# A change to a kernel

A Trainium2 kernel in raw Bass. Each change is traced through the code before it is run; then its result is given, and at the end why.

## The inputs

From the reference program:

~~~python
kernel_name = 'mk_pixart_resid_d1_seqx_r4_12a65c'
~~~

The reference program's inputs, by name, type and shape:

~~~text
x: float32 [16, 256, 512]
ctx_2048: float32 [16, 256, 512]
itok_B_779_1933: int32 [16]
L0_ffn_Wg: float32 [512, 8]
L0_ffn_w1: float32 [8, 512, 2048]
L0_ffn_w2: float32 [8, 2048, 512]
~~~

## The kernel

This version passes the check below. Parts that the changes do not touch are left out, as marked.

~~~python
from contextlib import ExitStack
import concourse.bass as bass
import numpy as np
from concourse import mybir
F32 = mybir.dt.float32
F32R = mybir.dt.float32r
I32 = mybir.dt.int32
U32 = mybir.dt.uint32
ALU = mybir.AluOpType
ACT = mybir.ActivationFunctionType
AX = mybir.AxisListType.X
P = 128
B, CH, D = 16, 256, 512
HEADS = 8
HD = CH // HEADS
HPG = P // HD
G = B * CH // P
S = B * CH
NC4 = D // P
E, TOPK, FF = 8, 2, 2048
# ... lines 21 to 23 left out
NF = FF // P
ROW = 528
# ... lines 26 to 28 left out
STACK = 3 * HD
COPIES = 6
MROWS = 2 * HPG
# ... lines 32 to 37 left out
HP = P // 2
# ... lines 39 to 41 left out
RING = 6
FILLS = CAP // P
LW = 16
KR = 5
def live(g):
    return 0 <= g < G
def pair_in(s):
    return s % 2 == 1 and 0 <= (s - 7) // 2 < B
def late(s):
    return s >= G
def disp_tile(disp, n):
    return disp.rearrange("(e n p) w -> e n p w", e=E, p=P)[n // 2, TB * (n % 2):TB * (n % 2) + TB].rearrange(
        "n p w -> p n w")
def bank_turns():
    s_turn, t_turn = {}, {}
    for s in range(SLOTS):
        for c in range(NC4):
            for i in range(HPG):
                if live(s):
# ... lines 61 to 68 stand in the diff
                    t_turn["vt", s - 1] = len(t_turn) + 1
                if i == 1 and c == 3 and (live(s - 5) or pair_in(s)):
                    s_turn["lp", s] = len(s_turn) + 1
                if i == 1 and c == 1 and live(s - 4):
                    s_turn["r", s - 4] = len(s_turn) + 1
    s_turn["total"] = len(s_turn) + 1
    return s_turn, t_turn
def attention_and_dispatch(nc, x_rows, ctx_rows, klen, wg, out_rows, disp, totals, fill, spare,
                           w1, w2, raw, raw_ld, xin, xin_ld):
    s_turn, t_turn = bank_turns()
    with ExitStack() as stack:
        def sb(name, shape, dt=F32):
            return stack.enter_context(nc.sbuf_tensor(name, shape, dt))
        def sem(name):
            return stack.enter_context(nc.semaphore(name))
        def sems(name, n):
            return [sem(f"{name}{i}") for i in range(n)]
        ident = sb("ident", [P, P])
# ... lines 87 to 89 left out
        klen_i = sb("klen_i", [P, B], I32)
        klen_f = sb("klen_f", [P, B])
        sharp = sb("sharp", [P, B])
        nhalf = sb("nhalf", [P, 1])
        tok_i = sb("tok_i", [P, G], I32)
        tok = sb("tok", [P, G])
        e_i = sb("e_i", [P, E], I32)
        e_f = sb("e_f", [P, E])
        e_row0 = sb("e_row0", [P, E])
        e_cap = sb("e_cap", [P, E])
        spare_i = sb("spare_i", [P, E, FILLS], I32)
        spare_0 = sb("spare_0", [P, E, FILLS])
        spare_f = sb("spare_f", [P, E, FILLS])
        spare_over = sb("spare_over", [P, E, FILLS])
        totals_f = sb("totals_f", [P, E])
        xt = [sb(f"xt{i}", [P, D]) for i in range(4)]
        xres = [sb(f"xres{i}", [P, D]) for i in range(4)]
        ct = [sb(f"ct{i}", [P, D]) for i in range(4)]
# ... lines 108 to 114 stand in the diff
        qlo = [sb(f"qlo{i}", [P, D], F32R) for i in range(2)]
        khi = [sb(f"khi{i}", [P, D], F32R) for i in range(2)]
        klo = [sb(f"klo{i}", [P, D], F32R) for i in range(2)]
# ... lines 118 to 124 stand in the diff
        r_wide = sb("r_wide", [HPG * LW, D // LW])
        r_hl = [sb(f"r_hl{i}", [HPG * LW, 2, D // LW], F32R) for i in range(2)]
        r_rows = [sb(f"r_rows{i}", [MROWS, D], F32R) for i in range(2)]
        to_dims = sb("to_dims", [MROWS, P], F32R)
        dims = sb("dims", [HPG, P])
        x1 = [sb(f"x1_{i}", [P, D]) for i in range(2)]
        st2 = [sb(f"st2_{i}", [P, 12]) for i in range(2)]
        xrow = sb("xrow", [P, RING, ROW])
        x2t = sb("x2t", [P, D])
        lg = [sb(f"lg{i}", [P, 2, E]) for i in range(2)]
        lmax = sb("lmax", [P, 2])
        lexp = sb("lexp", [P, 2, E])
        zsum = sb("zsum", [P, 2])
        zinv = sb("zinv", [P, 2])
        pr = sb("pr", [P, 2, E])
        top = sb("top", [P, 2, 8])
        topi = sb("topi", [P, 2, 8], U32)
        hot = sb("hot", [P, 2, TOPK, E])
        picked = sb("picked", [P, 2, E])
        before = [sb(f"before{i}", [P, 2, E]) for i in range(2)]
        over = sb("over", [P, 2, E])
        place = sb("place", [P, 2, E])
        chosen = sb("chosen", [P, 2, TOPK, E])
        rowf = sb("rowf", [P, 2, TOPK])
        rowd = [sb(f"rowd{i}", [P, 2 * TOPK], I32) for i in range(2)]
        zeros = sb("zeros", [P, 2 * TOPK], I32)
        rowi = [sb(f"rowi{i}", [P, 2 * TOPK], I32) for i in range(2)]
        ps_s = [stack.enter_context(nc.psum_tensor(f"ps_s{i}", [P, D], F32)) for i in range(3)]
        ps_t = [stack.enter_context(nc.psum_tensor(f"ps_t{i}", [P, D], F32)) for i in range(3)]
        ps_o = stack.enter_context(nc.psum_tensor("ps_o", [P, D], F32))
        ps_l = stack.enter_context(nc.psum_tensor("ps_l", [P, D], F32))
        klen_ld = sem("klen_ld"); wg_ld = sem("wg_ld")
        zeroed = sem("zeroed")
# ... lines 158 to 165 stand in the diff
        c_ld = sems("c_ld", 4)
        stack_ld = sems("stack_ld", KR)
        mrow_ld = sems("mrow_ld", KR)
        x1_st = sems("x1_st", 2)
        row_st = sems("row_st", RING)
        stat1 = sem("stat1"); var1 = sem("var1"); veps1 = sem("veps1"); rstd1 = sem("rstd1")
        rs1 = sem("rs1"); q_ready = sem("q_ready")
        qhi_ready = sem("qhi_ready"); khi_ready = sem("khi_ready")
# ... lines 174 to 180 stand in the diff
        dims_made = sem("dims_made"); dims_st = sem("dims_st"); x1_ready = sem("x1_ready")
        stat2 = sem("stat2"); var2 = sem("var2"); veps2 = sem("veps2"); rstd2 = sem("rstd2")
        x2_ready = sem("x2_ready"); zeros_ready = sem("zeros_ready")
        lg_saved = sem("lg_saved")
        total_ready = sem("total_ready"); spare_ready = sem("spare_ready")
        rt = {n: sem("rt_" + n) for n in (
            "lmax", "lexp", "zsum", "zinv", "pr", "top", "topi", "hot", "picked", "start", "before", "counted",
            "over", "place", "chosen", "rowf", "rowd", "rowi", "gate")}
        def by_dim(rows, g):
            return rows[g * P:g * P + P, :].rearrange("(h d) l -> d h l", h=HPG)
        def turns(g, ring):
            return g // ring + 1
        block = stack.enter_context(nc.Block())
        @block.sync
        def _(sp):
# ... lines 196 to 205 stand in the diff
                        sp.wait_ge(q_ready, g - 3)
                    sp.dma_start(xt[g % 4][:], by_dim(x_rows, g)).then_inc(x_ld[g % 4], 16)
                    if g >= 4:
                        sp.wait_ge(t_done, t_turn["vt", g - 4])
                        sp.wait_ge(klo_ready, g - 3)
                    sp.dma_start(ct[g % 4][:], by_dim(ctx_rows, g)).then_inc(c_ld[g % 4], 16)
                if s == -3:
                    sp.dma_start(klen_i[:], klen.rearrange("(a b) -> a b", a=1).to_broadcast([P, B])
                                 ).then_inc(klen_ld, 16)
                    sp.dma_start(wg_sb[:], wg.rearrange("(c p) e -> p c e", p=P)).then_inc(wg_ld, 16)
                if live(s - 3):
                    g = s - 3
                    if g >= 4:
                        sp.wait_ge(x1_ready, g - 3)
                    sp.dma_start(xres[g % 4][:], x_rows[g * P:g * P + P, :]).then_inc(res_ld[g % 4], 16)
                if late(s) and live(s - 3):
                    g = s - 3
                    sp.wait_ge(l_saved, g + 1)
                    if g >= 2:
                        sp.wait_ge(r_whole, g - 1)
                    sp.dma_start(l_wide[g % 2][:], l_sb[g % 2][0:P:HD, :].rearrange("h (c q) -> h c q", c=LW)
# ... lines 227 to 230 left out
                    for part in range(2):
                        sp.dma_start(r_rows[g % 2][HPG * part:HPG * part + HPG, :].bitcast(F32
                                     ).rearrange("h (c q) -> h c q", c=LW),
                                     r_hl[g % 2][:, part, :].bitcast(F32)).then_inc(r_ld[g % 2], 16)
# ... lines 235 to 241 left out
                if live(s + 2):
                    g = s + 2
                    if g >= KR:
                        sp.wait_ge(t_done, t_turn["t", g - KR, NC4 - 1, HPG - 1])
                    sp.wait_ge(khi_ready, g + 1)
                    sp.wait_ge(klo_ready, g + 1)
                    for to, k in ((0, khi), (1, klo), (2, khi)):
                        sp.dma_start(kst[g % KR][HD * to:HD * to + HD].bitcast(F32), k[g % 2][:].bitcast(F32)
                                     ).then_inc(stack_ld[g % KR], 16)
                    sp.wait_ge(qhi_ready, g + 1)
                    sp.wait_ge(qlo_ready, g + 1)
                    for to, q in ((0, qhi), (1, qhi), (2, qlo)):
                        sp.dma_start(qst[g % KR][HD * to:HD * to + HD].bitcast(F32), q[g % 2][:].bitcast(F32)
                                     ).then_inc(stack_ld[g % KR], 16)
            for n in range(2):
                sp.wait_ge(x1_st[n], 16 * (G // 2))
            for r in range(RING):
                sp.wait_ge(row_st[r], turns(G - 1 - (G - 1 - r) % RING, RING) * (16 * TOPK))
            sp.dma_start(xin[:].bitcast(F32), disp_tile(disp, 0)).then_inc(xin_ld, 16)
        @block.gpsimd
        def _(pool):
            nc.gpsimd.memset(nhalf[:], -0.5).then_inc(pool_const, 1)
            nc.gpsimd.memset(zeros[:], 0).then_inc(zeros_ready, 1)
            nc.gpsimd.memset(ident[:], 0.0).then_inc(zeroed, 1)
            nc.gpsimd.memset(ones[:], 1.0).then_inc(zeroed, 1)
            nc.gpsimd.iota(tok_i[:], [[P, G]], base=0, channel_multiplier=1).then_inc(pool_const, 1)
            nc.gpsimd.iota(e_i[:], [[1, E]], base=0, channel_multiplier=0).then_inc(pool_const, 1)
            nc.gpsimd.iota(spare_i[:], [[CAP, E], [P, FILLS]], base=0, channel_multiplier=1).then_inc(pool_const, 1)
            pool.wait_ge(zeroed, 2)
            nc.gpsimd.affine_select(out=ident[:], in_=ident[:], compare_op=ALU.not_equal, fill=1.0, base=0,
                                    pattern=[[-1, P]], channel_multiplier=1).then_inc(pool_const, 1)
            nc.gpsimd.affine_select(out=earlier[:], in_=ones[:], compare_op=ALU.is_gt, fill=0.0, base=0,
                                    pattern=[[1, P]], channel_multiplier=-1).then_inc(pool_const, 1)
            pool.wait_ge(pool_const, 6)
            pool.wait_ge(zeros_ready, 1)
            def residual(g):
                pool.wait_ge(s_free, s_turn["r", g])
                pool.wait_ge(res_ld[g % 4], 16 * turns(g, 4))
                if g >= 2:
                    pool.wait_ge(x1_st[g % 2], 16 * turns(g - 2, 2))
# ... lines 282 to 284 left out
            def dispatch(i):
                pool.wait_ge(rt["rowd"], i + 1)
                pool.wait_ge(rt["gate"], i + 1)
                if i >= 2:
                    for g in (2 * i - 4, 2 * i - 3):
                        pool.wait_ge(row_st[g % RING], turns(g, RING) * (16 * TOPK))
# ... lines 291 to 295 left out
                    for k in range(TOPK):
                        r = (2 * i + half) % RING
                        nc.gpsimd.indirect_dma_start(
                            out=disp[:, :], in_=xrow[:, r, :], in_offset=None,
                            out_offset=bass.IndirectOffsetOnAxis(
                                ap=rowi[i % 2][:, TOPK * half + k:TOPK * half + k + 1].bitcast(U32), axis=0),
                            bounds_check=E * CAP - 1, oob_is_err=False).then_inc(row_st[r], 16)
            def root2(g):
                pool.wait_ge(var2, g + 1)
                nc.gpsimd.tensor_scalar(st2[g % 2][:, 8:9], st2[g % 2][:, 7:8], EPS, None, ALU.add
                                        ).then_inc(veps2, 1)
                pool.wait_ge(veps2, g + 1)
                nc.gpsimd.tensor_tensor(st2[g % 2][:, 9:10], st2[g % 2][:, 8:9], nhalf[:], ALU.pow
                                        ).then_inc(rstd2, 1)
            for s in range(-2, SLOTS):
                if s == 0:
                    nc.gpsimd.memset(dims[:], 0.0).then_inc(dims_made, 1)
                    pool.wait_ge(dims_made, 1)
# ... lines 314 to 327 stand in the diff
                    nc.gpsimd.tensor_scalar(st1[g % 2][:, 8:9], st1[g % 2][:, 7:8], EPS, None, ALU.add
                                            ).then_inc(veps1, 1)
                    pool.wait_ge(veps1, g + 1)
                    nc.gpsimd.tensor_tensor(st1[g % 2][:, 9:10], st1[g % 2][:, 8:9], nhalf[:], ALU.pow
# ... lines 332 to 338 stand in the diff
                    g = s + 2
                    if g >= 2:
                        pool.wait_ge(stack_ld[(g - 2) % KR], turns(g - 2, KR) * (16 * COPIES))
                    pool.wait_ge(khi_ready, g + 1)
                    nc.gpsimd.tensor_tensor(klo[g % 2][:], ct[g % 4][:], khi[g % 2][:].bitcast(F32), ALU.subtract
                                            ).then_inc(klo_ready, 1)
                if live(s - 4) and not late(s):
                    residual(s - 4)
                if pair_in(s - 1):
                    dispatch((s - 8) // 2)
                if live(s - 4) and late(s):
                    residual(s - 4)
                    root2(s - 4)
                if live(s + 2):
                    g = s + 2
                    pool.wait_ge(qhi_ready, g + 1)
                    nc.gpsimd.tensor_tensor(qlo[g % 2][:], qf[:], qhi[g % 2][:].bitcast(F32), ALU.subtract
                                            ).then_inc(qlo_ready, 1)
                if live(s - 4) and not late(s):
                    root2(s - 4)
# ... lines 359 to 370 stand in the diff
        def _(act):
            disp_rows = disp.rearrange("(n p) w -> n p w", p=P)
            def keys_high(g):
                if g >= 2:
                    act.wait_ge(stack_ld[(g - 2) % KR], turns(g - 2, KR) * (16 * COPIES))
                act.wait_ge(c_ld[g % 4], 16 * turns(g, 4))
                nc.scalar.activation(khi[g % 2][:], ct[g % 4][:], ACT.Copy).then_inc(khi_ready, 1)
            for s in range(-2, SLOTS):
                for c in range(NC4):
# ... lines 380 to 386 stand in the diff
                            n = 4 * (s - 2) + c
                            act.wait_ge(t_done, t_turn["t", s - 2, c, i])
                            if i == 0 and n >= 3:
# ... lines 390 to 402 stand in the diff
                            act.wait_ge(t_done, k)
                            if g >= 1:
                                act.wait_ge(s_done, s_turn["lp", s - 1])
                            nc.scalar.activation(x2t[:], ps_t[(k - 1) % 3][:], ACT.Copy).then_inc(t_free, 1)
                        if i == 1 and c == 2 and live(s - 1):
                            g = s - 1
                            k = t_turn["vt", g]
                            act.wait_ge(t_done, k)
                            if g >= 4:
                                act.wait_ge(pv_done, 4 * (g - 3))
                            nc.scalar.activation(vt[g % 4][:].rearrange("p c (h d) -> p c d h", h=HPG),
                                                 ps_t[(k - 1) % 3][:].rearrange("p (c d h) -> p c d h", c=NC4, h=HPG),
                                                 ACT.Copy).then_inc(t_free, 1)
                        if (c, i) == (3, 0) and live(s - 3) and not late(s):
                            g = s - 3
                            act.wait_ge(r_ready, g + 1)
                            if g >= 2:
                                act.wait_ge(s_done, s_turn["r", g - 2])
                            for part in range(2):
                                act.dma_start(r_rows[g % 2][HPG * part:HPG * part + HPG, :].bitcast(F32
                                              ).rearrange("h (c q) -> h c q", c=LW),
                                              r_hl[g % 2][:, part, :].bitcast(F32)).then_inc(r_ld[g % 2], 16)
# ... lines 425 to 432 left out
                    if c == 0 and live(s - 3) and not late(s):
                        g = s - 3
                        act.wait_ge(pv_done, 4 * (g + 1))
                        if g >= 2:
                            act.wait_ge(x1_ready, g - 1)
                        nc.scalar.activation(o_sb[g % 2][:], ps_o[:], ACT.Copy).then_inc(o_saved, 1)
                        if g >= 2:
                            act.wait_ge(l_ld[g % 2], 16 * turns(g - 2, 2))
                        nc.scalar.activation(l_sb[g % 2][:], ps_l[:], ACT.Copy).then_inc(l_saved, 1)
                        act.wait_ge(l_saved, g + 1)
                        if g >= 2:
                            act.wait_ge(r_whole, g - 1)
                        act.dma_start(l_wide[g % 2][:], l_sb[g % 2][0:P:HD, :].rearrange("h (c q) -> h c q", c=LW)
                                      ).then_inc(l_ld[g % 2], 16)
                    if c == 1 and s >= 0 and live(s + 2):
                        keys_high(s + 2)
                    if live(s + 2) and c == (1 if s < 0 else 3):
                        g = s + 2
# ... lines 451 to 466 stand in the diff
        def _(dve):
            def bcast(ap, shape):
                return ap.unsqueeze(len(shape) - 1).to_broadcast(shape)
            def q_stats(g):
                dve.wait_ge(x_ld[g % 4], 16 * turns(g, 4))
                if g >= 2:
                    dve.wait_ge(rs1, g - 1)
                nc.vector.bn_stats(st1[g % 2][:, 0:6], xt[g % 4][:]).then_inc(stat1, 1)
            def q_var(g):
                dve.wait_ge(stat1, g + 1)
                nc.vector.bn_aggr(st1[g % 2][:, 6:8], st1[g % 2][:, 0:6]).then_inc(var1, 1)
            def q_scaled(g):
                dve.wait_ge(rs1, g + 1)
                if g >= 1:
                    dve.wait_ge(qlo_ready, g)
                nc.vector.tensor_scalar(qf[:], xt[g % 4][:], st1[g % 2][:, 6:7], st1[g % 2][:, 10:11],
                                        ALU.subtract, ALU.mult).then_inc(q_ready, 1)
            def x_scaled(g):
                dve.wait_ge(rstd2, g + 1)
                if g >= RING:
                    dve.wait_ge(row_st[g % RING], turns(g - RING, RING) * (16 * TOPK))
# ... lines 488 to 494 stand in the diff
                    for i in range(2):
# ... lines 496 to 512 stand in the diff
                    q_var(s + 2)
# ... lines 514 to 520 stand in the diff
                    for i in range(HPG):
                        if live(s):
                            k = s_turn["s", s, c, i]
                            dve.wait_ge(s_done, k)
                            if c == 0 and i == 0 and s >= 2:
                                dve.wait_ge(nmax_ready, s - 1)
                            nc.vector.tensor_reduce(nmax[s % 2][:, i, c:c + 1], ps_s[(k - 1) % 3][:], AX, ALU.max,
                                                    negate=True).then_inc(s_free, 1)
                        if (c, i) == (0, 0) and pair_in(s):
                            n = (s - 7) // 2 + 1
                            dve.wait_ge(lg_saved, s - 5)
                            if n >= 2:
                                dve.wait_ge(rt["lexp"], 2 * n - 2)
                            nc.vector.tensor_reduce(lmax[:], lg[(n - 1) % 2][:], AX, ALU.max, negate=True
                                                    ).then_inc(rt["lmax"], 1)
                        if (c, i) == (0, 1) and live(s - 5) and late(s):
                            x_scaled(s - 5)
                        if (c, i) == (0, 1) and pair_in(s - 1):
                            n = (s - 8) // 2 + 1
                            dve.wait_ge(rt["place"], n)
                            nc.vector.tensor_tensor(chosen[:], hot[:],
                                                    place[:].unsqueeze(2).to_broadcast([P, 2, TOPK, E]), ALU.mult
# ... lines 543 to 550 left out
                                dve.wait_ge(rt["rowi"], n - 2)
                            nc.vector.tensor_copy(rowd[(n - 1) % 2][:], rowf[:].rearrange("p h k -> p (h k)")
                                                  ).then_inc(rt["rowd"], 1)
                        if (c, i) == (3, 0) and live(s - 4):
                            g = s - 4
                            dve.wait_ge(x1_ready, g + 1)
                            nc.vector.bn_stats(st2[g % 2][:, 0:6], x1[g % 2][:]).then_inc(stat2, 1)
                        if (c, i) == (3, 1) and live(s - 4):
                            g = s - 4
                            dve.wait_ge(stat2, g + 1)
                            nc.vector.bn_aggr(st2[g % 2][:, 6:8], st2[g % 2][:, 0:6]).then_inc(var2, 1)
                        if (c, i) == (0, 3) and live(s - 5) and not late(s):
                            x_scaled(s - 5)
                        if (c, i) == (0, 3) and live(s - 3) and late(s):
                            g = s - 3
                            dve.wait_ge(pv_done, 4 * (g + 1))
                            dve.wait_ge(x1_ready, g - 1)
                            dve.wait_ge(o_saved, g)
                            dve.wait_ge(l_saved, g)
# ... lines 570 to 575 stand in the diff
                            n = (s - 7) // 2 + 1
                            dve.wait_ge(rt["lexp"], 2 * n)
                            nc.vector.reduce_sum(zsum[:], lexp[:], AX).then_inc(rt["zsum"], 1)
                            dve.wait_ge(rt["zsum"], n)
                            nc.vector.reciprocal(zinv[:], zsum[:]).then_inc(rt["zinv"], 1)
                        if (c, i) == (1, 1) and pair_in(s):
                            n = (s - 7) // 2 + 1
                            dve.wait_ge(rt["zinv"], n)
                            nc.vector.tensor_tensor(pr[:], lexp[:], bcast(zinv[:], [P, 2, E]), ALU.mult
                                                    ).then_inc(rt["pr"], 1)
                            dve.wait_ge(rt["pr"], n)
                            for h in range(2):
                                nc.vector.max(top[:, h, :], pr[:, h, :]).then_inc(rt["top"], 1)
                            g = s - 7
                            nc.vector.tensor_scalar(xrow[:, g % RING:g % RING + 2, IDCOL].bitcast(I32),
                                                    tok[:, g:g + 2], 1.0, None, ALU.mult)
                        if (c, i) == (1, 0) and live(s + 2):
                            q_var(s + 2)
                        if (c, i) == (2, 2) and live(s - 3):
                            g = s - 3
                            dve.wait_ge(l_ld[g % 2], 16 * turns(g, 2))
# ... lines 597 to 600 left out
                            if g >= 2:
                                dve.wait_ge(r_ld[g % 2], 32 * turns(g - 2, 2))
# ... lines 603 to 611 left out
                        if (c, i) == (1, 3) and pair_in(s):
                            n = (s - 7) // 2 + 1
                            dve.wait_ge(rt["topi"], n * 2)
                            nc.vector.tensor_tensor(hot[:],
                                                    e_f[:].unsqueeze(1).unsqueeze(1).to_broadcast([P, 2, TOPK, E]),
                                                    topi[:, :, 0:TOPK].unsqueeze(3).to_broadcast([P, 2, TOPK, E]),
# ... lines 618 to 636 left out
                        if (c, i) == (3, 1) and live(s - 5):
# ... lines 638 to 640 left out
                            done = nc.vector.tensor_copy(lg[g // 2 % 2][:, g % 2, :], ps_s[(k - 1) % 3][:, 0:E])
                            done.then_inc(lg_saved, 1)
                        if (c, i) == (3, 1) and pair_in(s):
# ... lines 644 to 647 left out
                            nc.vector.tensor_tensor(over[:], pos, e_cap[:].unsqueeze(1).to_broadcast([P, 2, E]), ALU.is_ge
# ... lines 649 to 665 left out
                        if (c, i) == (3, 3) and live(s):
                            dve.wait_ge(s_free, s_turn["s", s, 3, 3])
                            dve.sem_inc(nmax_done, 1)
# ... lines 669 to 686 left out
        def _(pe):
# ... lines 688 to 691 left out
            def t_bank(k):
                if k > 3:
                    pe.wait_ge(t_free, k - 3)
                return ps_t[(k - 1) % 3]
            def weighted(g, c):
                n = 4 * g + c
                pe.wait_ge(t_free, t_turn["t", g, c, HPG - 1])
                if c == 0:
                    pe.wait_ge(t_free, t_turn["vt", g])
# ... lines 701 to 703 left out
                for h in range(HPG):
                    hd = slice(HD * h, HD * h + HD)
                    nc.tensor.matmul(ps_o[hd, :], vt[g % 4][:, c, hd], probs[n % 3][:, h, :],
                                     start=(c == 0), stop=(c == NC4 - 1))
                for h in range(HPG):
                    hd = slice(HD * h, HD * h + HD)
                    done = nc.tensor.matmul(ps_l[hd, :], ones[:, 0:HD], probs[n % 3][:, h, :],
                                            start=(c == 0), stop=(c == NC4 - 1))
                done.then_inc(pv_done, 1)
            pe.wait_ge(pool_const, 6)
            for s in range(SLOTS):
                for c in range(NC4):
                    for i in range(HPG):
                        cols = slice(P * i, P * i + P)
                        if live(s):
                            if c == 0 and i == 0:
                                pe.wait_ge(stack_ld[s % KR], turns(s, KR) * (16 * COPIES))
                            bank = s_bank(s_turn["s", s, c, i])
                            nc.tensor.matmul(bank[:], qst[s % KR][0:STACK, c, cols], kst[s % KR][0:STACK, c, :],
                                             start=True, stop=True).then_inc(s_done, 1)
                        if live(s - 2):
# ... lines 725 to 743 stand in the diff
                            bank = t_bank(t_turn["x2t", g])
                            for q in range(NC4):
                                done = nc.tensor.transpose(bank[:, P * q:P * q + P], xrow[:, g % RING, P * q:P * q + P],
                                                           ident[:])
                            done.then_inc(t_done, 1)
                        if i == 1 and c == 2 and live(s - 1):
                            g = s - 1
                            pe.wait_ge(c_ld[g % 4], 16 * turns(g, 4))
                            bank = t_bank(t_turn["vt", g])
                            for q in range(NC4):
                                done = nc.tensor.transpose(bank[:, P * q:P * q + P], ct[g % 4][:, P * q:P * q + P], ident[:])
                            done.then_inc(t_done, 1)
                        if i == 1 and c == 3 and (live(s - 5) or pair_in(s)):
                            bank = s_bank(s_turn["lp", s])
                            if pair_in(s):
                                n = (s - 7) // 2 + 1
                                pe.wait_ge(rt["before"], n)
                                pos = bank[:, 2 * E:4 * E]
                                nc.tensor.matmul(pos, earlier[:], picked[:].rearrange("p h e -> p (h e)"),
                                                 start=True, stop=False)
                                done = nc.tensor.matmul(pos, ones[:], before[(n - 1) % 2][:].rearrange("p h e -> p (h e)"),
                                                        start=False, stop=True)
                            if live(s - 5):
                                pe.wait_ge(t_free, t_turn["x2t", s - 5])
                                if s == 5:
                                    pe.wait_ge(wg_ld, 16)
                                for q in range(NC4):
                                    done = nc.tensor.matmul(bank[:, 0:E], x2t[:, P * q:P * q + P], wg_sb[:, q, :],
                                                            start=(q == 0), stop=(q == NC4 - 1))
                            done.then_inc(s_done, 1)
                        if i == 1 and c == 1 and live(s - 4):
                            g = s - 4
                            pe.wait_ge(r_ld[g % 2], 32 * turns(g, 2))
                            if g == 0:
                                pe.wait_ge(dims_st, 32)
                            bank = s_bank(s_turn["r", g])
                            nc.tensor.matmul(bank[:], to_dims[:], r_rows[g % 2][:], start=True, stop=True).then_inc(s_done, 1)
# ... lines 781 to 785 left out
            bank = s_bank(s_turn["total"])
            nc.tensor.matmul(bank[:, 0:E], ones[:], before[B % 2][:, 0, :], start=True, stop=True).then_inc(s_done, 1)
def layer(nc, x, ctx, klen, wg, w1, w2, out, disp):
# ... lines 789 to 791 left out
    with ExitStack() as stack:
        totals = stack.enter_context(nc.sbuf_tensor("totals", [P, E], I32))
        fill = stack.enter_context(nc.sbuf_tensor("fill", [P, ROW], F32))
# ... lines 795 to 797 left out
        xin = stack.enter_context(nc.sbuf_tensor("xin", [P, TB, ROW], F32R))
        xin_ld = stack.enter_context(nc.semaphore("xin_ld"))
        attention_and_dispatch(nc, x_rows, ctx_rows, klen, wg, out_rows, disp, totals, fill, spare, w1, w2, raw, raw_ld,
                               xin, xin_ld)
        experts(nc, w1, w2, out_rows, disp, totals, fill, spare, raw, raw_ld, xin[:].bitcast(F32), xin_ld)
# ... lines 803 to 811 left out
def experts(nc, w1, w2, out_rows, disp, totals, fill, spare, raw, raw_ld, xin, xin_ld):
    N = 2 * E
    with ExitStack() as stack:
        def sb(name, shape, dt=F32):
            return stack.enter_context(nc.sbuf_tensor(name, shape, dt))
        def sem(name):
            return stack.enter_context(nc.semaphore(name))
        ident = sb("ident2", [P, P])
# ... lines 820 to 839 left out
        ps_x = stack.enter_context(nc.psum_tensor("ps_x", [P, T], F32))
        ps_h = [stack.enter_context(nc.psum_tensor(f"ps_h{i}", [P, T], F32)) for i in range(3)]
        ps_y = [stack.enter_context(nc.psum_tensor(f"ps_y{i}", [P, D], F32)) for i in range(TB)]
# ... lines 843 to 884 left out
        def turned_rows(e, first, count, b):
            return disp_e[e, first:first + count, P * b:P * b + P].rearrange("(a j) q -> j a q", j=Q)
        def tail_rows(e, first, count):
            return disp_e[e, first:first + count, D:ROW].rearrange("(b p) w -> p b w", p=P)
# ... lines 889 to 951 left out
        def _(pool):
            nc.gpsimd.memset(zeros[:], 0).then_inc(zeroed, 1)
            nc.gpsimd.memset(y_end[:], 0.0).then_inc(zeroed, 1)
            nc.gpsimd.memset(ident[:], 0.0).then_inc(zeroed, 1)
            pool.wait_ge(zeroed, 3)
            nc.gpsimd.affine_select(out=ident[:], in_=ident[:], compare_op=ALU.not_equal, fill=1.0, base=0,
                                    pattern=[[-1, P]], channel_multiplier=1).then_inc(ident_ready, 1)
# ... lines 959 to 997 left out
            def fill_spare(e):
                for n in range(FILLS):
                    nc.gpsimd.indirect_dma_start(
                        out=disp[:, :], in_=fill[:], in_offset=None,
# ... lines 1002 to 1022 left out
        def _(act):
            def cut(e, i):
                k = PIECES * e + i
                act.wait_ge(raw_ld[k % NRAW], 16 * (k // NRAW + 1))
                nc.scalar.activation(piece(w1hi, w2hi, i), raw_view(raw, k), ACT.Copy).then_inc(w_hi, 1)
            def x_high(n, c):
# ... lines 1029 to 1032 left out
                nc.scalar.activation(xhi[n % 2][:, c, :], (ps_y[c] if n == 0 else ps_x)[:], ACT.Copy).then_inc(xhi_ready, 1)
            def end_high(e, half):
                act.wait_ge(ex_done[half], e + 1)
                nc.scalar.activation(ex[:, :, :, 0, :], ex_rows, ACT.Copy).then_inc(ehi_ready[half], 1)
# ... lines 1037 to 1040 left out
            def end_moved(e, j, q):
# ... lines 1042 to 1045 left out
                nc.scalar.activation(hrow[q % 2], end_bank(2 * e, q)[HP:P, :], ACT.Copy).then_inc(eu_moved, 1)
# ... lines 1047 to 1255 left out
        def _(pe):
            for i in range(WARM):
                nc.tensor.matmul(ps_h[i % 3][:, 0:P], fill[:, 0:P], fill[:, P:2 * P], start=True, stop=True)
            pe.wait_ge(ident_ready, 1)
            def x_turn(c):
                pe.wait_ge(xin_ld, 16)
                for b in range(TB):
                    done = nc.tensor.transpose(ps_y[c][:, P * b:P * b + P], xin[:, b, c:D:NC4], ident[:])
                done.then_inc(x0_done, 1)
            def up(n, f):
# ... lines 1266 to 1274 left out
                for c in range(NC4):
# ... lines 1276 to 1279 left out
                    done = nc.tensor.matmul(to, w1lo[:, c, fs], xhi[n % 2][:, c, :], start=False, stop=(c == NC4 - 1))
                done.then_inc(h_done, 1)
            def down(n, f, blocks=range(TB)):
# ... lines 1283 to 1286 left out
                for b in blocks:
# ... lines 1288 to 1297 left out
                    done = nc.tensor.matmul(ps_y[b][:], hlo[k % 2][:, bs], w2hi[:, f, :], start=False, stop=(f == NF - 1))
                    if f == NF - 1:
                        done.then_inc(y_done, 1)
            def end_up(e, j, q, steps=range(2 * NC4)):
# ... lines 1302 to 1307 left out
                for step in steps:
                    c = step // 2
                    done = nc.tensor.matmul(end_bank(2 * e, q)[:], ex[:, j % 2, c, :, :], (w1hi, w1lo)[step % 2][:, c, D * q:D * q + D],
                                            start=(step == 0), stop=(step == 2 * NC4 - 1))
                if 2 * NC4 - 1 in steps:
                    done.then_inc(eu_done, 1)
            def end_over(e, j, q):
# ... lines 1315 to 1318 left out
                for i in range(NC4):
                    done = nc.tensor.transpose(ps_x[:, HP * i:HP * i + HP], hrow[q % 2][:, P * i:P * i + P],
                                               ident[0:HP, 0:HP])
                done.then_inc(et_done, 1)
            def end_down(e, j, q):
# ... lines 1324 to 1327 left out
                for step in range(2 * NC4):
                    i = step // 2
                    done = nc.tensor.matmul(ps_y[j][:], eh[q % 2][:, i, :, :], (w2hi, w2lo)[step % 2][:, NC4 * q + i, :],
                                            start=(q == 0 and step == 0), stop=(q == NC4 - 1 and step == 2 * NC4 - 1))
                done.then_inc(ed_done, 1)
# ... lines 1333 to 1395 left out
~~~

## The check

Each version is built for the chip and then run in the instruction-level simulator with its race detector on. The run must end, and the outputs must be finite and agree with the reference within bounds. A version can fail by a data race, a semaphore race, a deadlock, NaN or inf, wrong values, a read of memory that it has not written, or a refusal by the build. The simulator fills memory that was never written with NaN and refuses most reads of bytes that still belong to an earlier tile.

## Change 1, to the kernel above

~~~diff
--- before.py
+++ after.py
@@ -61,8 +61,6 @@
                     s_turn["s", s, c, i] = len(s_turn) + 1
                 if live(s - 2):
                     t_turn["t", s - 2, c, i] = len(t_turn) + 1
-                if i == 1 and c == 1 and live(s - 1):
-                    t_turn["m", s - 1] = len(t_turn) + 1
                 if i == 1 and c == 2 and live(s - 5):
                     t_turn["x2t", s - 5] = len(t_turn) + 1
                 if i == 1 and c == 2 and live(s - 1):
@@ -108,7 +106,6 @@
         qst = [sb(f"qst{i}", [P, HPG, D], F32R) for i in range(KR)]
         kst = [xin[:, :, 0:D] if i == XIN_AT else sb(f"kst{i}", [P, HPG, D], F32R) for i in range(KR)]
         probs = [sb(f"probs{i}", [P, HPG, D]) for i in range(3)]
-        sel = probs[2]
         vt = [sb(f"vt{i}", [P, NC4, P]) for i in range(4)]
         qf = sb("qf", [P, D])
         qhi = [sb(f"qhi{i}", [P, D], F32R) for i in range(2)]
@@ -118,7 +115,7 @@
         st1 = [sb(f"st1_{i}", [P, 12]) for i in range(2)]
         nmax = [sb(f"nmax{i}", [P, NC4, HPG]) for i in range(2)]
         nmax_hl = [sb(f"nmax_hl{i}", [P, NC4, HD]) for i in range(2)]
-        mrow = sb("mrow", [HD, D], F32R)
+        nturn = [sb(f"nturn{i}", [P, NC4, HD]) for i in range(2)]
         o_sb = [sb(f"o_sb{i}", [P, D]) for i in range(2)]
         l_sb = [sb(f"l_sb{i}", [P, D]) for i in range(2)]
         l_wide = [sb(f"l_wide{i}", [HPG * LW, D // LW]) for i in range(2)]
@@ -158,8 +155,7 @@
         pool_const = sem("pool_const")
         dve_const = sem("dve_const")
         sharp_ln = sem("sharp_ln")
-        sel_made = sem("sel_made")
-        sel_st = sem("sel_st")
+        ones_made = sem("ones_made")
         fill_st = sem("fill_st")
         x_ld = sems("x_ld", 4)
         res_ld = sems("res_ld", 4)
@@ -174,7 +170,7 @@
         qlo_ready = sem("qlo_ready"); klo_ready = sem("klo_ready")
         s_done = sem("s_done"); s_free = sem("s_free")
         t_done = sem("t_done"); t_free = sem("t_free")
-        nmax_done = sem("nmax_done"); nmax_hi = sem("nmax_hi"); nmax_ready = sem("nmax_ready")
+        nmax_done = sem("nmax_done"); nmax_hi = sem("nmax_hi"); nmax_ready = sem("nmax_ready"); nmax_turned = sem("nmax_turned")
         pv_done = sem("pv_done"); o_saved = sem("o_saved"); l_saved = sem("l_saved")
         l_ld = sems("l_ld", 2); r_ld = sems("r_ld", 2)
         r_whole = sem("r_whole"); r_hi = sem("r_hi"); r_ready = sem("r_ready")
@@ -196,10 +192,13 @@
             for s in range(-3, SLOTS):
                 if live(s - 1):
                     g = s - 1
-                    sp.wait_ge(t_free, t_turn["m", g])
-                    sp.dma_start(qst[g % KR][STACK:STACK + MROWS, :, :].bitcast(F32),
-                                 mrow[0:MROWS, :].bitcast(F32).unsqueeze(1).to_broadcast([MROWS, HPG, D])
-                                 ).then_inc(mrow_ld[g % KR], 16)
+                    sp.wait_ge(nmax_turned, g + 1)
+                    for a in range(NC4):
+                        for part in range(2):
+                            first = HD * a + HPG * part
+                            sp.dma_start(qst[g % KR][STACK + part:STACK + part + 1, :, :].bitcast(F32).rearrange(
+                                         "o h (i a j) -> o h i a j", i=NC4, a=NC4)[:, :, :, a, :],
+                                         nturn[g % 2][first:first + HPG, :, :]).then_inc(mrow_ld[g % KR], 16)
                 if live(s + 3):
                     g = s + 3
                     if g >= 4:
@@ -314,14 +313,6 @@
                     dims_hd = dims[:].rearrange("p (h d) -> p h d", h=HPG)
                     nc.gpsimd.affine_select(out=dims_hd, in_=dims_hd, compare_op=ALU.not_equal, fill=1.0, base=0,
                                             pattern=[[-1, HPG], [0, HD]], channel_multiplier=1).then_inc(dims_made, 1)
-                    pool.wait_ge(dve_const, 1)
-                    for part in range(2):
-                        if part:
-                            pool.wait_ge(sel_made, 1)
-                        nc.gpsimd.affine_select(out=sel[STACK:P], in_=sel[STACK:P], compare_op=ALU.not_equal, fill=1.0,
-                                                base=-HPG * part, pattern=[[-1, HPG], [0, D]],
-                                                channel_multiplier=1).then_inc(sel_made, 1)
-                    pool.wait_ge(sel_made, 2)
                 if live(s + 2):
                     g = s + 2
                     pool.wait_ge(var1, g + 1)
@@ -332,7 +323,7 @@
                                             ).then_inc(rstd1, 1)
                     pool.wait_ge(rstd1, g + 1)
                     if g == 0:
-                        pool.wait_ge(dve_const, 3)
+                        pool.wait_ge(dve_const, 2)
                     nc.gpsimd.tensor_tensor(st1[g % 2][:, 10:11], st1[g % 2][:, 9:10], sharp[:, g // 2:g // 2 + 1],
                                             ALU.mult).then_inc(rs1, 1)
                 if live(s + 2):
@@ -359,12 +350,14 @@
                 if live(s):
                     pool.wait_ge(nmax_done, s + 1)
                     if s >= 2:
-                        pool.wait_ge(t_done, t_turn["m", s - 2])
+                        pool.wait_ge(nmax_turned, s - 1)
                     nc.gpsimd.tensor_copy(nmax_hl[s % 2][:, :, 0:HPG].bitcast(F32R), nmax[s % 2][:]
                                           ).then_inc(nmax_hi, 1)
                     pool.wait_ge(nmax_hi, s + 1)
-                    nc.gpsimd.tensor_tensor(nmax_hl[s % 2][:, :, HPG:MROWS], nmax[s % 2][:],
+                    nc.gpsimd.tensor_tensor(nmax_hl[s % 2][:, :, HPG:MROWS].bitcast(F32R), nmax[s % 2][:],
                                             nmax_hl[s % 2][:, :, 0:HPG], ALU.subtract).then_inc(nmax_ready, 1)
+                if 0 <= s < KR:
+                    nc.gpsimd.memset(kst[s][STACK:STACK + 2], 1.0).then_inc(ones_made, 1)
             for r in range(RING):
                 pool.wait_ge(row_st[r], turns(G - 1 - (G - 1 - r) % RING, RING) * (16 * TOPK))
         @block.scalar
@@ -380,7 +373,7 @@
                     if c == 0 and s < 0:
                         keys_high(s + 2)
                     if s == -2 and c == 0:
-                        act.wait_ge(dve_const, 2)
+                        act.wait_ge(dve_const, 1)
                         nc.scalar.activation(sharp[:], klen_f[:], ACT.Ln).then_inc(sharp_ln, 1)
                     for i in range(HPG):
                         if live(s - 2):
@@ -390,13 +383,6 @@
                                 act.wait_ge(pv_done, n - 2)
                             k = t_turn["t", s - 2, c, i]
                             nc.scalar.activation(probs[n % 3][:, i, :], ps_t[(k - 1) % 3][:], ACT.Exp).then_inc(t_free, 1)
-                        if i == 1 and c == 1 and live(s - 1):
-                            g = s - 1
-                            k = t_turn["m", g]
-                            act.wait_ge(t_done, k)
-                            if g >= 1:
-                                act.wait_ge(mrow_ld[(g - 1) % KR], 16 * turns(g - 1, KR))
-                            nc.scalar.activation(mrow[:], ps_t[(k - 1) % 3][0:HD, :], ACT.Copy).then_inc(t_free, 1)
                         if i == 1 and c == 2 and live(s - 5):
                             g = s - 5
                             k = t_turn["x2t", g]
@@ -451,16 +437,12 @@
                         act.wait_ge(q_ready, g + 1)
                         nc.scalar.activation(qhi[g % 2][:], qf[:], ACT.Copy).then_inc(qhi_ready, 1)
                 if s == 0:
-                    act.wait_ge(sel_made, 2)
-                    for i in range(KR):
-                        act.dma_start(kst[i][STACK:STACK + MROWS].bitcast(F32), sel[STACK:STACK + MROWS]
-                                      ).then_inc(sel_st, 16)
                     act.wait_ge(dims_made, 2)
                     for part in range(2):
                         act.dma_start(to_dims[HPG * part:HPG * part + HPG, :].bitcast(F32), dims[:]).then_inc(dims_st, 16)
                 if 1 <= s <= FILLS // 2:
                     if s == 1:
-                        act.wait_ge(dve_const, 5)
+                        act.wait_ge(dve_const, 4)
                     for n in (2 * s - 2, 2 * s - 1):
                         act.dma_start(disp_rows[n], fill[:]).then_inc(fill_st, 16)
         @block.vector
@@ -488,7 +470,6 @@
                 nc.vector.tensor_scalar(xrow[:, g % RING, 0:D], x1[g % 2][:], st2[g % 2][:, 6:7],
                                         st2[g % 2][:, 9:10], ALU.subtract, ALU.mult).then_inc(x2_ready, 1)
             dve.wait_ge(klen_ld, 16)
-            nc.vector.memset(sel[:], 0.0).then_inc(dve_const, 1)
             nc.vector.tensor_copy(klen_f[:], klen_i[:]).then_inc(dve_const, 1)
             for s in range(-2, SLOTS):
                 if s == -1:
@@ -496,17 +477,17 @@
                         nc.vector.memset(nmax_hl[i][:], 0.0)
                     nc.vector.memset(xrow[:, :, IDCOL:ROW], 0.0)
                     nc.vector.memset(fill[:], 0.0).then_inc(dve_const, 1)
-                    dve.wait_ge(dve_const, 4)
+                    dve.wait_ge(dve_const, 3)
                     nc.vector.memset(fill[:, IDCOL:IDCOL + 1].bitcast(I32), S).then_inc(dve_const, 1)
                     dve.wait_ge(pool_const, 6)
                     nc.vector.tensor_copy(tok[:], tok_i[:])
                     nc.vector.tensor_copy(spare_0[:], spare_i[:])
                     nc.vector.tensor_copy(e_f[:], e_i[:]).then_inc(dve_const, 1)
-                    dve.wait_ge(dve_const, 6)
+                    dve.wait_ge(dve_const, 5)
                     nc.vector.tensor_scalar(e_row0[:], e_f[:], float(CAP), None, ALU.mult)
                     nc.vector.tensor_scalar(e_cap[:], e_f[:], float(CAP), float(CAP), ALU.mult, ALU.add)
                     nc.vector.memset(before[0][:, 0, :], 0.0).then_inc(dve_const, 1)
-                    dve.wait_ge(dve_const, 7)
+                    dve.wait_ge(dve_const, 6)
                     nc.vector.tensor_copy(before[0][0:1, 0, :], e_row0[0:1, :]).then_inc(rt["start"], 1)
                 if s < 0:
                     q_stats(s + 2)
@@ -514,7 +495,7 @@
                     if s == -2:
                         dve.wait_ge(sharp_ln, 1)
                         nc.vector.tensor_scalar(sharp[:], sharp[:], SCALE, None, ALU.mult).then_inc(dve_const, 1)
-                        dve.wait_ge(dve_const, 3)
+                        dve.wait_ge(dve_const, 2)
                     q_scaled(s + 2)
                     continue
                 for c in range(NC4):
@@ -570,6 +551,12 @@
                             dve.wait_ge(l_ld[g % 2], 16 * turns(g - 2, 2))
                             nc.vector.tensor_copy(l_sb[g % 2][:], ps_l[:]).then_inc(l_saved, 1)
                             nc.vector.tensor_copy(o_sb[g % 2][:], ps_o[:]).then_inc(o_saved, 1)
+                        if (c, i) == (0, 2) and live(s - 1):
+                            g = s - 1
+                            dve.wait_ge(nmax_ready, g + 1)
+                            if g >= 2:
+                                dve.wait_ge(mrow_ld[(g - 2) % KR], (16 * 2 * NC4) * turns(g - 2, KR))
+                            nc.vector.transpose(nturn[g % 2][:], nmax_hl[g % 2][:]).then_inc(nmax_turned, 1)
                         if (c, i) == (0, 1) and live(s + 2):
                             q_stats(s + 2)
                         if (c, i) == (1, 0) and pair_in(s):
@@ -725,19 +712,12 @@
                             g = s - 2
                             cols = slice(P * c, P * c + P)
                             if c == 0 and i == 0:
-                                pe.wait_ge(mrow_ld[g % KR], 16 * turns(g, KR))
-                                if g == 0:
-                                    pe.wait_ge(sel_st, 16 * KR)
+                                pe.wait_ge(mrow_ld[g % KR], (16 * 2 * NC4) * turns(g, KR))
+                                if g < KR:
+                                    pe.wait_ge(ones_made, g + 1)
                             bank = t_bank(t_turn["t", g, c, i])
-                            nc.tensor.matmul(bank[:], kst[g % KR][0:STACK + MROWS, i, cols],
-                                             qst[g % KR][0:STACK + MROWS, i, :], start=True, stop=True).then_inc(t_done, 1)
-                        if i == 1 and c == 1 and live(s - 1):
-                            g = s - 1
-                            pe.wait_ge(nmax_ready, g + 1)
-                            bank = t_bank(t_turn["m", g])
-                            for q in range(NC4):
-                                done = nc.tensor.transpose(bank[0:HD, P * q:P * q + P], nmax_hl[g % 2][:, q, :], ident[:])
-                            done.then_inc(t_done, 1)
+                            nc.tensor.matmul(bank[:], kst[g % KR][0:STACK + 2, i, cols],
+                                             qst[g % KR][0:STACK + 2, i, :], start=True, stop=True).then_inc(t_done, 1)
                         if i == 1 and c == 2 and live(s - 5):
                             g = s - 5
                             pe.wait_ge(x2_ready, g + 1)
~~~

### Trace

1. The hunks in order.
- `bank_turns`: `t_turn["m", ·]` is dropped.
- Buffers: the `sel` alias of `probs[2]` and `mrow` go; `nturn` (2 × [128, 4, 32] F32) arrives.
- Semaphores: `sel_made` and `sel_st` go; `ones_made` and `nmax_turned` arrive.
- SP: one broadcast DMA into `qst` rows 96..103 becomes eight DMAs into rows 96 and 97.
- Pool: the `affine_select`s on `sel` go; the `dve_const` wait drops by one; the `nmax_hl` guard changes; the low half is written as F32R; `kst[s][96:98]` is set to 1.0 for s = 0..4.
- ACT: the `mrow` copy and `sel` DMAs go; `dve_const` waits drop by one.
- DVE: the `sel` memset goes; its waits drop by one; a `transpose` is added at (0,2).
- PE: contraction shrinks from 104 to 98 rows; the `nmax_hl` transposes go; waits change.

2. Layout. Sizes are HD = 32, HPG = 4, STACK = 96, NC4 = 4, G = 32. `nmax[p, i, c]` holds minus the maximum for query 128i + p and head c. `nmax_hl[p, i, r]` has r = head for the high part and r = 4 + head for the low part. A 32×32 block transpose of [128, 128] gives `nturn[32a + r, i, j] = nmax_hl[32a + j, i, r]`. The Trainium skill says the VectorE transpose works on independent 32×32 blocks, which is exactly this grid.

3. Does the DMA put the values where the product needs them? For a = 2, part = 1, `first` = 68, so source partitions are 68..71, giving r = 4..7, heads 0..3. The destination `[:, :, :, a, :]` is row 97, offset h·512 + i·128 + 64 + j. Query 128i + 32·2 + j matches partition 64 + j. Four values of a cover 0..127 of every block; two parts fill both rows. The source has 4·4·32 = 512 elements and the destination 1·4·4·32 = 512, in the same order h, i, j.

4. The shapes are [1,4,4,32] and [4,4,32]. Is unequal rank accepted? The retained load writes `l_wide` [64, 32] from a [4, 16, 32] view, so a DMA pairs by element order there. Destination dim 0 is a single partition, and later steps stay within its row of 2048 elements, which also meets the partition rule.

5. The product. Out[key, query] for head i adds `kst[96]·qst[96, i, q] + kst[97]·qst[97, i, q]`, that is 1·hi + 1·lo. Formerly the selector picked rows by head; now each head's slot already holds its own maximum. The same exponent shift results. The low part used to be rounded by the F32R `mrow`; now `.bitcast(F32R)` on the Pool output does it, as the high part already did. DVE and DMA then only move bits.

6. `nmax_hl` lifetime. Columns 8..31 are zeroed by DVE at s = -1, so the whole transpose input is written. Pool at stage s waits `nmax_turned >= s - 1`: at s = 2 that is 1, group 0 turned; at s = 31 it is 30, group 29 turned. The transpose waits `nmax_ready >= g + 1`. Both directions are closed.

7. `nturn` lifetime. The transpose for g = 2 waits `mrow_ld[0] >= 128`; eight DMAs of 16 make 128. For g = 7 it waits `mrow_ld[0] >= 256`, after groups 0 and 5. For g = 31 it waits on group 29, `mrow_ld[4]`, turns 6, 768. Every wait is for the full sum, so could a later group's increments meet it? Group g + 3's DMAs follow a later `nmax_turned`, issued after this DVE wait. No premature count exists.

8. `qst` rows 96 and 97 against earlier PE reads. For group 5 at SP s = 6, the iteration s = 3 had already waited `t_turn["t", 0, 3, 3]`. SP is the same waiting queue, so the removed `t_free` wait is not needed. PE at stage g + 2 waits `mrow_ld[g % KR] >= 128 * turns(g, KR)` before reading.

9. The ones. Pool fills `kst[s]` rows 96 and 97 at s = 0..4, each increment in order. PE waits `ones_made >= g + 1` for g = 0..4; later groups reuse rows nobody overwrites, since stack DMAs write rows 0..95. Score matmuls read `0:STACK` only. For the `xin` alias the slice is [2, 4, 512] with row pitch 528, inside the tensor. The final `xin` load comes after all `row_st` counts, which follow the PE reads.

10. Is the memset legal? Its operand has dtype F32R, start partition 96, two partitions. SBUF and GpSimd are compatible, and 4-byte alignment holds. The surviving code memsets F32 and I32 tensors where printed, and moves constants such as `dims` into `to_dims` through DMA. The Trainium skill does not say whether a memset may carry the F32R dtype. This stays an open risk; no printed line refuses it. An unrounded-operand objection would be answered by 1.0 being exact and the output being typed F32R. The fp32 3-D `transpose` operand is likewise not described beyond the blocks.

11. Deadlock question: DVE at stage s, (0,2) now waits for Pool's end of stage s - 1. That needs `nmax_done` s, incremented by DVE at (3,3) of stage s - 1; `qhi_ready` for group s + 1, from ACT at c = 3 of stage s - 1; and `var2`, from DVE (3,1) of stage s - 1. All precede the new wait. PE may fill three `ps_s` banks and stop, but Pool needs none of those. SP iteration s waits for this transpose; the `x_ld` needed by DVE (0,1) comes from SP iteration s - 1, and stack s from iteration s - 2. At s = 32, `live(31)` still runs the transpose, since it is not under `live(s)`. No cycle forms.

12. `dve_const`. Increments are now klen_f 1, sharp 2, fill 3, its id column 4, e_f 5, before 6. The waits are ACT 1 and 4, Pool 2, DVE 2, 3, 5, 6. Each names its own producer. Whether left-out lines wait on this semaphore cannot be told.

13. PSUM turns. With "m" gone from the table, PE issues and ACT frees the remaining `ps_t` turns in table order: exps, then x2t, then vt at (2,1). Modulo-3 banks stay consistent. The removed ACT wait protected only `mrow`; the removed PE wait protected only its `nmax_hl` read, now on DVE. `sel`'s sharing with `probs[2]` disappears with its guards. SBUF shrinks: 2048 bytes out, 1024 in.

14. Weighing. Every new byte has a writer and an ordering wait. The riskiest ordered access is the `nturn` rewrite against the eight DMAs, closed by `dve.wait_ge(mrow_ld[(g - 2) % KR], (16 * 2 * NC4) * turns(g - 2, KR))`. The remaining doubt is a build refusal of the F32R memset. The forecast is that the version passes.

Verdict before the run: it passes the check (chance of passing: 73 in 100).

### Result

The version was refused by the build.

~~~text
AssertionError: memset: ap has dtype dt.float32r, which MEMSET cannot write (the compiler back end fails NEFF generation with NCC_IXCG864, an ISA check); memset a float32 bitcast of the access pattern instead, ap.bitcast(dt.float32), which fills it with the constant's float32 bits (a float32r matmul truncates the low 12 mantissa bits of whatever the tile holds)
  line 1373, in kernel: layer(nc, *args, out, disp)
  line 780, in layer: attention_and_dispatch(nc, x_rows, ctx_rows, klen, wg, out_rows, disp, totals, fill, spare, w1, w2, raw, raw_ld,
  line 260, in attention_and_dispatch: @block.gpsimd
  line 360, in _: nc.gpsimd.memset(kst[s][STACK:STACK + 2], 1.0).then_inc(ones_made, 1)
~~~

## Trying a fix

Step 10 of the trace named this risk. The refusal for dtype float32r at line 360 is `nc.gpsimd.memset(kst[s][STACK:STACK + 2], 1.0)`, reached from lines 1373, 780 and 260. Each `kst` is F32R, so the output needs a float32 view; no other printed memset has an F32R output.

~~~diff
--- before.py
+++ after.py
@@ -358,5 +358,5 @@
                                             nmax_hl[s % 2][:, :, 0:HPG], ALU.subtract).then_inc(nmax_ready, 1)
                 if 0 <= s < KR:
-                    nc.gpsimd.memset(kst[s][STACK:STACK + 2], 1.0).then_inc(ones_made, 1)
+                    nc.gpsimd.memset(kst[s][STACK:STACK + 2].bitcast(F32), 1.0).then_inc(ones_made, 1)
             for r in range(RING):
                 pool.wait_ge(row_st[r], turns(G - 1 - (G - 1 - r) % RING, RING) * (16 * TOPK))
~~~

The memset now writes float32, and the low 12 mantissa bits of 1.0 are zero, so the matmul reads exactly 1.0. The same bitcast already works on `kst` slices in the stack DMAs, the `xin` view among them. Extent, count and waits stay. The refusal may have hidden another, on the three-dimensional fp32 `transpose` or the eight DMAs into a single partition. The orderings traced look closed, so passing is the likelier outcome. Chance of passing: 77 in 100.

The patched version failed with a data race.

~~~text
RaceCondition: Serialization hazard (Pool instruction with Q7 core 6 writing SBUF partitions 96-111 then Pool instruction with Q7 core 0 writing SBUF partitions 96-111): the earlier instruction is Pool instruction #33 and engine Pool is only synchronized with Pool instructions through #32 when the current instruction issues; two Q7 cores both reading, or both writing, the same 16 SBUF partitions at the same time can corrupt data and hang the Pool engine (seen on trn2 hardware). Make the Pool engine wait for the earlier instruction's completion before it issues the current one.
Earlier instruction:
I-1050 :  PL TensorTensor wait:S[nmax_hi]>=1 out=[dt.float32r@nmax_hl0_set+4:[[128, 128], [32, 4], [1, 4]]] in=[dt.float32@nmax0_set:[[16, 128], [1, 16]], dt.float32@nmax_hl0_set:[[128, 128], [32, 4], [1, 4]]] op=AluOpType.subtract  update:S[nmax_ready]++1
Current instruction:
[cut]
~~~

### A second try, on top of the first

The refused dtype is gone; the first patch uncovered a race. `nmax_hi >= 1` and `nmax_hl0` place the earlier TensorTensor at s = 0. Its start partition is 0, so core 6 writes partitions 96-111. The current instruction is cut, but the added memset follows at once and starts at STACK = 96, where core 0 writes them. Pool has waited for #32, the `tensor_copy`, and not for #33. A wait on `nmax_ready` must stand before each memset. The turn back is also open: after the memset, the first Pool operation of the next stage that starts at 0 puts core 6 there while core 0 may still write, so a wait on `ones_made` must follow. The deleted code likewise waited for `sel_made` 2 after its own writes at STACK.

~~~diff
--- before.py
+++ after.py
@@ -358,5 +358,7 @@
                                             nmax_hl[s % 2][:, :, 0:HPG], ALU.subtract).then_inc(nmax_ready, 1)
                 if 0 <= s < KR:
+                    pool.wait_ge(nmax_ready, s + 1)
                     nc.gpsimd.memset(kst[s][STACK:STACK + 2].bitcast(F32), 1.0).then_inc(ones_made, 1)
+                    pool.wait_ge(ones_made, s + 1)
             for r in range(RING):
                 pool.wait_ge(row_st[r], turns(G - 1 - (G - 1 - r) % RING, RING) * (16 * TOPK))
~~~

At s = 0..4 the TensorTensor makes `nmax_ready` s + 1 and the memset makes `ones_made` s + 1, so both counts are reached by Pool's own completed work and no cycle arises. Both sides of every memset are closed, and later stages have no Pool operand starting at 96 in the printed lines. The run had not gone past s = 0, so the eight DMAs, the DVE transpose and the values are still untested. Chance of passing: 80 in 100.

The patched version passed the check.

The patched version passed, so the DMAs, the transpose and the values hold in the simulator; it was not run on a chip. The float32 view and the wait on `nmax_ready` cure the two faults shown, and the change is kept. The wait on `ones_made` answers a hazard read from the code, and no run tested it alone.

## Why change 1 failed

The rule behind the refusal comes from the message: the output pattern of a MEMSET may not be typed float32r. Before the change no such memset existed; the F32 `sel` was filled and moved by DMA into `kst[i][STACK:STACK + MROWS].bitcast(F32)`.

The first try's run showed a second fault. The Trainium skill, in "GPSIMD Engine Reference", says that consecutive Pool instructions are no barrier between the Q7 cores. The cores are counted from the operand's start partition, so two instructions with different starts can put two cores on the same 16 partitions, even in unrelated tiles. Only a wait for the earlier instruction's completion, or an explicit drain, separates them. Before the change, `pool.wait_ge(sel_made, 2)` closed the writes at STACK before the operations from partition 0 that followed.

On a chip. The build refuses this version, so no program exists and nothing reaches a chip.

The trace in hindsight. Step 10 reached the right instruction and the right property, the F32R dtype of a memset, then left it open with "no printed line refuses it". Step 14 named a build refusal of this memset as the remaining doubt and still forecast a pass. That `tensor_tensor`, `tensor_copy` and `activation` may write an F32R output does not show that MEMSET may. The argument that 1.0 is exact answers an objection about precision, not one about which types an opcode can write.

The printed code gave a strong hint, though not the rule. Constants meant for F32R tiles are made in F32 and carried over by DMA through `.bitcast(F32)`, as `dims` into `to_dims`. The new memset is the only one that the printed code shows writing an F32R pattern directly.

Step 9 checked the order of the ones against PE and against the other writers of `kst`, but not against Pool's own neighbouring instructions. Step 10 named "start partition 96" and drew nothing from it. Step 14's "Every new byte has a writer and an ordering wait" thus left out the order between Q7 cores, which does not depend on shared bytes. The counts in steps 7, 12 and 13 hold on recount.

To carry over. When a change fills a float32r tile with a direct memset, check the dtype of the memset's output pattern: MEMSET cannot write float32r, and a float32 bitcast of the pattern, as the message says, cures it. When two Pool compute instructions start at different partitions, check also whether they put different Q7 cores on the same 16 partitions, both reading or both writing; where they do, a completion wait or an explicit drain must stand between them, before and after the new instruction alike.
